# A change to a kernel

A Trainium2 kernel in raw Bass. Each change is traced through the code before it is run; then its result is given, and at the end why.

## The inputs

From the reference program:

~~~python
kernel_name = 'mk_seq_postln_d1_jaxref_r8_7d66d2'
~~~

The reference program's inputs, by name, type and shape:

~~~text
L0_attn_x: float32 [4, 1024, 256]
L0_attn_in_proj_w: float32 [1160, 256]
L0_attn_conv_w: float32 [640, 4]
L0_attn_conv_b: float32 [640]
L0_attn_dt_bias: float32 [8]
L0_attn_A_log: float32 [8]
L0_attn_D: float32 [8]
L0_attn_ssm_norm_w: float32 [512]
L0_attn_out_proj_w: float32 [256, 512]
L0_attn_norm_mamba_w: float32 [256]
L0_attn_norm_moe_w: float32 [256]
L0_attn_gate_w: float32 [8, 256]
L0_attn_w1: float32 [8, 1024, 256]
L0_attn_w2: float32 [8, 256, 1024]
L0_attn_sp1_w: float32 [128, 256]
L0_attn_sp1_b: float32 [128]
L0_attn_sp2_w: float32 [128, 128]
L0_attn_sp2_b: float32 [128]
L0_attn_harm_w: float32 [5, 128]
L0_attn_harm_b: float32 [5]
L0_attn_unc_w: float32 [1, 128]
L0_attn_unc_b: float32 [1]
L0_attn_tox_w: float32 [1, 128]
L0_attn_tox_b: float32 [1]
L0_ffn_w_gate: int8 [256, 1024]
L0_ffn_w_up: int8 [256, 1024]
L0_ffn_w_down: int8 [1024, 256]
L0_ffn_s_gate: float32 [1024]
L0_ffn_s_up: float32 [1024]
L0_ffn_s_down: float32 [256]
~~~

## The kernel

This version passes the check below. Parts that the changes do not touch are left out, as marked.

~~~python
from contextlib import ExitStack
import concourse.bass as bass
from concourse import mybir
F32 = mybir.dt.float32
F32R = mybir.dt.float32r
I32 = mybir.dt.int32
U32 = mybir.dt.uint32
I8 = mybir.dt.int8
ALU = mybir.AluOpType
ACT = mybir.ActivationFunctionType
AX = mybir.AxisListType
P = 128
D = 256
KD = D // P
# ... lines 15 to 19 left out
NH = 8
HD = DI // NH
CONV = DI + 2 * NS
KC = CONV // P
TAPS = 4
PROJ = 2 * DI + 2 * NS + NH
COL_X, COL_BC, COL_DT = DI, 2 * DI, 2 * DI + 2 * NS
GT = 512
CH = GT // P
NG = T // GT
# ... lines 30 to 49 left out
def flat(ap):
    return ap.rearrange("p a b -> p (a b)")
def wait(eng, sem, value):
    if value > 0:
        eng.wait_ge(sem, value)
FFN_W = 2 * KD * FF + KF * D
MAX_ITEMS = 2 * T // ROWS + NE
NQ = CH * NG
SEQ = L // P
LA_T, DECAYS, CONVS, X_INS = 2, 6, 3, 3
# ... lines 60 to 77 left out
def inters(q):
    return q - (q + SEQ - 1) // SEQ
def keeps(q):
    return q - q // SEQ
def mids(q):
    return inters(q) - q // SEQ
def window(it):
    return (it + 5) // CH, (it + 1) % CH
def mamba_phase(nc, io, dram, cst, routing):
    with ExitStack() as ctx:
# ... lines 88 to 91 left out
        ident, le, gt, lt, ones = cst["ident"], cst["le"], cst["gt"], cst["lt"], cst["ones"]
        half, zero1 = cst["half"], cst["zero1"]
        w_hi = sb("w_hi", [P, KD, PROJ], F32R)
        w_lo = sb("w_lo", [P, KD, PROJ], F32R)
# ... lines 96 to 100 left out
        conv_w = sb("conv_w", [P, KC, TAPS])
        conv_b = sb("conv_b", [P, KC])
# ... lines 103 to 111 left out
        h_hi = sb("h_hi", [P, KD, GT], F32R)
        h_lo = sb("h_lo", [P, KD, GT], F32R)
# ... lines 114 to 118 left out
        la_t = sb("la_t", [P, LA_T, NH, P])
        decay = sb("decay", [P, DECAYS, NH, P])
        raw = sb("raw", [P, 2, KC, TAPS - 1 + GT])
        conv = sb("conv", [P, CONVS, GT])
        xbc = sb("xbc", [P, 2, KC, GT])
        c_low = sb("c_low", [NS, 2, GT])
# ... lines 125 to 155 left out
        bank = [ctx.enter_context(nc.psum_tensor(f"bank{i}", [P, 512], F32)) for i in range(8)]
        proj_ps = bank[0:2]
# ... lines 158 to 163 left out
        s = {n: sem(n) for n in (
            "weights_in", "small_in", "w_split", "w_scaled", "a_exp", "a_ready", "iota_ready", "sides_ready",
            "x_loaded0", "x_loaded1", "x_loaded2", "ss_ready", "ms_ready", "rs_ready", "xn_ready", "ht_done",
            "h_hi_ready", "h_lo_ready", "dt_done", "soft_in", "soft_exp", "soft_link", "la_ready", "cum_done",
            "pex_ready", "dtend_ready", "lat_ready", "seg_done", "decay_ready", "tile_done", "raw_ready",
            "tap_ready", "conv_link", "conv_ready", "xbc_ready", "c_moved0", "c_moved1", "halo_ready",
            "z_done", "z_ready", "s1_done", "b_ready", "cb_ready", "xdt_ready", "m_ready", "xend_ready",
            "statep_ready", "inter_done", "intra_done", "state_done", "state_ready", "yin_ready", "ytok_ready",
            "yg_ready", "yss_ready", "yt_done", "yt_ready", "out_done", "ms2_ready", "rs2_ready", "h1_ready",
            "xres_ready", "hss_ready", "ms3_ready", "rs3_ready", "xm_ready", "xmt_done", "xmt_ready",
            "logit_done", "logit_ready", "route_link", "hot_ready", "rank_done", "rank_read", "rows_ready",
            "xres_stored", "xm_sent", "counts_link")}
# ... lines 176 to 181 stand in the diff
                wait(sp, s["xres_ready"], CH * (g - X_INS + 1))
                sp.dma_start(x_in[:, g % X_INS], io["x"][g]).then_inc(s[f"x_loaded{g % X_INS}"], 16)
            def project(g):
                sp.wait_ge(s["xbc_ready"], KC * g + 1)
                sp.dma_start(c_low[:, g % 2], xbc[NS:2 * NS, g % 2, KC - 1, :]).then_inc(s[f"c_moved{g % 2}"], 16)
            def store(g):
                wait(sp, s["xres_stored"], 16 * g)
                sp.wait_ge(s["xres_ready"], CH * (g + 1))
                sp.dma_start(dram["x_res"][g], x_res[:, g % 2]).then_inc(s["xres_stored"], 16)
            load(0)
            w_stage = decay[:].rearrange("p a h t -> p (a h t)")[:, 0:KD * PROJ].rearrange("p (k n) -> p k n", k=KD)
# ... lines 193 to 210 left out
            sp.wait_ge(s["xres_stored"], 16 * NG)
            sp.wait_ge(s["c_moved0"], 16 * NG // 2)
            sp.wait_ge(s["c_moved1"], 16 * NG // 2)
        @block.gpsimd
        def _(pool):
            nc.gpsimd.iota(iota_e[:], pattern=[[1, NE]], base=0, channel_multiplier=0,
                           allow_small_or_imprecise_dtypes=True).then_inc(s["iota_ready"], 1)
            nc.gpsimd.iota(base_e[:], pattern=[[REGION, NE]], base=0, channel_multiplier=0,
                           allow_small_or_imprecise_dtypes=True).then_inc(s["iota_ready"], 1)
            def norm(g):
# ... lines 221 to 229 stand in the diff
            def decayed_state(q):
                pool.wait_ge(s["state_ready"], keeps(q))
                pool.wait_ge(s["pex_ready"], q // CH + 1)
                at = 2 * CH * NH + q % CH * NH // 2
                nc.gpsimd.tensor_tensor(state_p[:], state[:], bcast(pex[:, q // CH % 2, at:at + NH // 2], 2, HD),
                                        ALU.mult).then_inc(s["statep_ready"], 1)
            def y_norm(q):
                pool.wait_ge(s["ms2_ready"], q + 1)
                nc.gpsimd.tensor_tensor(tail_stat[:, q % 2, 2:3], tail_stat[:, q % 2, 1:2], half[:, 0:1], ALU.pow)\
                    .then_inc(s["rs2_ready"], 1)
            def h1_norm(q):
                pool.wait_ge(s["ms3_ready"], q + 1)
                nc.gpsimd.tensor_tensor(tail_stat[:, q % 2, 5:6], tail_stat[:, q % 2, 4:5], half[:, 0:1], ALU.pow)\
                    .then_inc(s["rs3_ready"], 1)
            def send(g, chunks):
                if chunks[0] == 0:
                    pool.wait_ge(s["rows_ready"], g + 1)
                    wait(pool, s["xm_sent"], 16 * 2 * CH * g)
                for c in chunks:
                    for k in range(2):
                        n = 2 * c + k
# ... lines 251 to 257 stand in the diff
                    h1_norm(it - 2)
# ... lines 259 to 278 stand in the diff
            pool.wait_ge(s["xm_sent"], 16 * 2 * CH * NG)
        @block.scalar
        def _(act):
            def squares(g):
                act.wait_ge(s[f"x_loaded{g % X_INS}"], 16 * (g // X_INS + 1))
                wait(act, s["ms_ready"], g)
                wait(act, s["ht_done"], KD * g)
                for c in range(CH):
                    nc.scalar.activation(x_norm[:, c], x_in[:, g % X_INS, c, :], ACT.Square,
                                         accum_out=stat[:, 0, c:c + 1]).then_inc(s["ss_ready"], 1)
            def h_parts(g):
                for k in range(KD):
                    act.wait_ge(s["ht_done"], KD * g + k + 1)
                    nc.scalar.activation(h_hi[:, k], proj_ps[1 - k][:], ACT.Copy, scale=nm_w[:, k:k + 1])\
                        .then_inc(s["h_hi_ready"], 1)
            def softplus(g):
                act.wait_ge(s["soft_in"], g + 1)
                nc.scalar.preload_act_table_set("natural_log_exp_and_others")
                nc.scalar.activation(soft[:, 2], soft[:, 1], ACT.Exp).then_inc(s["soft_exp"], 1)
                act.wait_ge(s["soft_exp"], 2 * g + 1)
                nc.scalar.activation(soft[:, 3], soft[:, 2], ACT.Ln, bias=1.0).then_inc(s["soft_exp"], 1)
            def sums_exp(g):
                act.wait_ge(s["cum_done"], g + 1)
                nc.scalar.activation(pex[:, g % 2], cum_ps, ACT.Exp).then_inc(s["pex_ready"], 1)
            def seg_exp(g, c):
                q = CH * g + c
# ... lines 305 to 316 stand in the diff
                act.wait_ge(s["raw_ready"], n + 1)
                wait(act, s["xbc_ready"], n - CONVS + 1)
                nc.scalar.activation(conv[:, n % CONVS], raw[:, g % 2, k, TAPS - 1:], ACT.Identity,
                                     bias=conv_b[:, k:k + 1], scale=conv_w[:, k, TAPS - 1:]).then_inc(s["tap_ready"], 1)
            def conv_out(g, i):
                k, n = tile_of(i), KC * g + i
                act.wait_ge(s["conv_ready"], n + 1)
                wait(act, s["intra_done"], CH * (g - 1))
                if k == KC - 1 and g >= 2:
                    act.wait_ge(s[f"c_moved{g % 2}"], 16 * (g // 2))
                nc.scalar.activation(xbc[:, g % 2, k, :], conv[:, n % CONVS], ACT.Silu).then_inc(s["xbc_ready"], 1)
            def z_out(g, c):
# ... lines 329 to 331 left out
                nc.scalar.activation(z_act[:, g % 2, c, :], proj_ps[1 - c % 2][:], ACT.Silu).then_inc(s["z_ready"], 1)
# ... lines 333 to 346 left out
            def yt_out(q):
                act.wait_ge(s["yt_done"], q + 1)
                wait(act, s["out_done"], q)
                nc.scalar.activation(flat(y_t[:]), yt_ps[:], ACT.Copy).then_inc(s["yt_ready"], 1)
# ... lines 351 to 357 left out
                g, c = divmod(q, CH)
                act.wait_ge(s["rs3_ready"], q + 1)
                if c == 0:
                    wait(act, s["xm_sent"], 16 * 2 * CH * (g - 1))
                nc.scalar.activation(xm[:, g % 2, c, :], h1[:, q % 2], ACT.Copy, scale=tail_stat[:, q % 2, 5:6])\
                    .then_inc(s["xm_ready"], 1)
            def xmt_out(q):
                act.wait_ge(s["xmt_done"], q + 1)
                wait(act, s["logit_done"], q)
                nc.scalar.activation(xm_t[:], xmt_ps, ACT.Copy).then_inc(s["xmt_ready"], 1)
# ... lines 368 to 400 stand in the diff
                    tap(g, 2)
                if ahead and w == 2:
                    z_out(g, 0)
                    z_out(g, 1)
                if ahead and w == 3:
                    sums_exp(g)
                    seg_exp(g, 0)
                if 0 <= it - 2:
                    xmt_out(it - 2)
                if scan:
                    yt_out(it)
# ... lines 412 to 433 stand in the diff
            mm = nc.tensor.matmul
            def split_mm(out, a_hi, a_lo, b_hi, b_lo, first, last):
                mm(out, a_hi, b_hi, start=first, stop=False)
                mm(out, a_hi, b_lo, start=False, stop=False)
                return mm(out, a_lo, b_hi, start=False, stop=last)
# ... lines 439 to 445 stand in the diff
                    i.then_inc(s["ht_done"], 1)
            def dt_proj(g, c):
                if c == 0:
                    wait(pe, s["yg_ready"], CH * g - 3)
                t = slice(c * P, (c + 1) * P)
                for k in range(KD):
                    i = split_mm(dt_ps[:, c * NH:(c + 1) * NH], h_hi[:, k, t], h_lo[:, k, t],
                                 w_hi[:, k, COL_DT:], w_lo[:, k, COL_DT:], k == 0, k == KD - 1)
                if c == CH - 1:
                    i.then_inc(s["dt_done"], 1)
            def tile(g, i):
                n = KC * g + i
                if i == 0:
                    if g == 0:
# ... lines 460 to 471 stand in the diff
                t = slice(c * P, (c + 1) * P)
                if c < 2:
                    pe.wait_ge(s["raw_ready"], KC * g + KC - 1 + c)
                else:
                    pe.wait_ge(s["z_ready"], CH * g + c - 1)
                for k in range(KD):
                    r = split_mm(proj_ps[1 - c % 2][:], h_hi[:, k, t], h_lo[:, k, t],
                                 w_hi[:, k, 0:DI], w_lo[:, k, 0:DI], k == 0, k == KD - 1)
                r.then_inc(s["z_done"], 1)
            def sums(g):
                if g == 0:
                    pe.wait_ge(s["sides_ready"], 1)
                pe.wait_ge(s["la_ready"], g + 1)
                wait(pe, s["yg_ready"], CH * g - 1)
                for n, m in enumerate((le, gt)):
                    mm(cum_ps[:, 32 * n:32 * n + 32], m[:], la[:].rearrange("p c h -> p (c h)"), start=True, stop=True)
                to = cum_ps[:, 64:80].rearrange("p (c h) -> p c h", c=CH)
                mm(to, side[:, NS:3 * NS], la[:, :, 0:NH // 2], start=True, stop=False)
                mm(to, side[:, 0:2 * NS], la[:, :, NH // 2:], start=False, stop=True).then_inc(s["cum_done"], 1)
            def seg(g, c):
                q = CH * g + c
                pe.wait_ge(s["lat_ready"], q + 1)
# ... lines 494 to 502 stand in the diff
                t = slice(c * P, (c + 1) * P)
                if q % SEQ:
                    pe.wait_ge(s["state_ready"], keeps(q))
                    wait(pe, s["yin_ready"], inters(q))
                    wait(pe, s["xmt_ready"], q - 2)
                    wait(pe, s["yt_ready"], q)
                    mm(inter_ps[0], c_low[:, g % 2, t], flat(state[0:NS]), start=True, stop=True)\
                        .then_inc(s["inter_done"], 1)
                    mm(inter_ps[1], xbc[NS:2 * NS, g % 2, KC - 1, t], flat(state[NS:2 * NS]),
# ... lines 512 to 517 left out
                for k in range(KI):
                    mm(intra_ps[:, k * P:(k + 1) * P], xbc[:, g % 2, k, t], d_diag[:, k], start=k == 0, stop=False)
                pe.wait_ge(s["m_ready"], q + 1)
                pe.wait_ge(s["xdt_ready"], q + 1)
                for h in range(NH):
                    i = mm(intra_ps[:, h * HD:(h + 1) * HD], decay[:, q % DECAYS, h, :], x_dt[:, q % 2, h, :],
                           start=False, stop=h == NH - 1)
                i.then_inc(s["intra_done"], 1)
            def hand_on(q):
# ... lines 527 to 529 left out
                xe = flat(x_end[:, q % 2])
                mm(state_ps, b_tok[:, q % 2, NS:3 * NS], xe[:, 0:DI // 2], start=True, stop=False)
                mm(state_ps, b_tok[:, q % 2, 0:2 * NS], xe[:, DI // 2:], start=False, stop=True)\
                    .then_inc(s["state_done"], 1)
            def front(q):
                g, c = divmod(q, CH)
                t = slice(c * P, (c + 1) * P)
                if c == 0:
                    pe.wait_ge(s["xbc_ready"], KC * (g + 1))
# ... lines 539 to 545 left out
                nc.tensor.transpose(bt_ps, xbc[0:NS, g % 2, KC - 1, t], ident[0:NS, 0:NS])
                mm(cb_ps, xbc[0:NS, g % 2, KC - 1, t], c_low[:, g % 2, t], start=True, stop=True)\
                    .then_inc(s["s1_done"], 1)
            def y_transposes(q):
                pe.wait_ge(s["yg_ready"], q + 1)
                wait(pe, s["yt_ready"], q)
                wait(pe, s["yin_ready"], inters(q + 1))
# ... lines 553 to 555 left out
            def out_proj(q):
# ... lines 557 to 560 left out
                for k in range(KI):
                    i = mm(out_ps, y_t[:, k, :], w_out[:, k, :], start=k == 0, stop=k == KI - 1)
                i.then_inc(s["out_done"], 1)
            def xm_transposes(q):
# ... lines 565 to 567 left out
                wait(pe, s["yin_ready"], inters(min(q + 3, NQ)))
                for k in range(KD):
                    i = nc.tensor.transpose(xmt_ps[:, k * P:(k + 1) * P], xm[:, g % 2, c, k * P:(k + 1) * P], ident[:])
                i.then_inc(s["xmt_done"], 1)
            def gate_logits(q):
                pe.wait_ge(s["xmt_ready"], q + 1)
                wait(pe, s["logit_ready"], q)
                pe.wait_ge(s["state_ready"], keeps(min(q + 3, NQ)))
                pe.wait_ge(s["h1_ready"], min(q + 2, NQ))
                for k in range(KD):
                    i = mm(logit_ps, xm_t[:, k * P:(k + 1) * P], gate_w[:, k], start=k == 0, stop=k == KD - 1)
# ... lines 579 to 590 stand in the diff
                    within(it)
                if 0 <= it - 1 < NQ:
                    out_proj(it - 1)
# ... lines 594 to 603 stand in the diff
                    tile(g, 3)
                    dt_proj(g, 1)
                if ahead and w == 2:
                    z_tile(g, 0)
                    z_tile(g, 1)
                if ahead and w == 3:
                    sums(g)
                    seg(g, 0)
                if scan and it % SEQ != SEQ - 1:
                    hand_on(it)
                if 0 <= it - 2:
                    xm_transposes(it - 2)
# ... lines 616 to 626 stand in the diff
                    dt_proj(g, 3)
# ... lines 628 to 636 stand in the diff
        @block.vector
        def _(dve):
            tt, stt, ts = nc.vector.tensor_tensor, nc.vector.scalar_tensor_tensor, nc.vector.tensor_scalar
            nc.vector.memset(raw[:, 0, :, 0:TAPS - 1], 0.0).then_inc(s["halo_ready"], 1)
            nc.vector.memset(b_tok[:], 0.0)
            nc.vector.memset(side[:, 0:NS], 0.0)
            nc.vector.memset(side[:, 2 * NS:], 0.0)
            nc.vector.memset(side[:, NS:2 * NS], 1.0).then_inc(s["sides_ready"], 1)
            dve.wait_ge(s["small_in"], 16 * SMALL_DMAS)
            ts(a_neg[:], a_log[:], A_LOG_MAX, None, ALU.min).then_inc(s["a_exp"], 1)
# ... lines 647 to 652 left out
                i = ts(gate_w[:, k], gate_w[:, k], moe_w[:, k:k + 1], None, ALU.mult)
            i.then_inc(s["w_scaled"], 1)
            dve.wait_ge(s["a_exp"], 2)
            ts(a_neg[:], a_neg[:], -1.0, None, ALU.mult).then_inc(s["a_ready"], 1)
            w_stage = decay[:].rearrange("p a h t -> p (a h t)")[:, 0:KD * PROJ].rearrange("p (k n) -> p k n", k=KD)
            dve.wait_ge(s["weights_in"], 16)
            for k in range(KD):
                nc.vector.tensor_copy(w_hi[:, k], w_stage[:, k]).then_inc(s["w_split"], 1)
            for k in range(KD):
                dve.wait_ge(s["w_split"], k + 1)
# ... lines 663 to 672 stand in the diff
                        .then_inc(s["xn_ready"], 1)
            def h_parts(g):
                for k in range(KD):
                    dve.wait_ge(s["h_hi_ready"], KD * g + k + 1)
                    stt(h_lo[:, k], proj_ps[1 - k][:], nm_w[:, k:k + 1], h_hi[:, k].bitcast(F32),
                        ALU.mult, ALU.subtract).then_inc(s["h_lo_ready"], 1)
            def softplus_in(g):
                link = Link(dve, s["soft_link"], SOFT_LINKS * g)
                v = soft[:, 0]
                dve.wait_ge(s["dt_done"], g + 1)
                link(tt(v, dt_ps, dt_bias[:].rearrange("p c h -> p (c h)"), ALU.add))
                stt(soft[:, 1], v, -1.0, v, ALU.mult, ALU.min).then_inc(s["soft_in"], 1)
# ... lines 685 to 702 left out
            def end_weights(g):
                dve.wait_ge(s["pex_ready"], g + 1)
                wait(dve, s["xend_ready"], keeps(CH * (g - 1)))
                tt(dt_end[:, g % 2], dt[:, g % 2], pex[:, g % 2, 32:64], ALU.mult).then_inc(s["dtend_ready"], 1)
            def halo(g):
                dve.wait_ge(s["raw_ready"], KC * g)
                nc.vector.tensor_copy(raw[:, 1, :, 0:TAPS - 1], raw[:, 0, :, GT:]).then_inc(s["halo_ready"], 1)
            def convolve(g, i):
                k, n = tile_of(i), KC * g + i
                dve.wait_ge(s["tap_ready"], n + 1)
                dve.wait_ge(s["halo_ready"], (g + 1) // 2 + 1)
                link = Link(dve, s["conv_link"], (TAPS - 2) * n)
                acc = conv[:, n % CONVS, :]
                for m in range(TAPS - 1):
                    r = stt(acc, raw[:, g % 2, k, m:m + GT], conv_w[:, k, m:m + 1], acc, ALU.mult, ALU.add)
                    if m < TAPS - 2:
                        link(r)
                r.then_inc(s["conv_ready"], 1)
            def middle(q):
                g, c = divmod(q, CH)
                if q % SEQ:
                    dve.wait_ge(s["inter_done"], 2 * inters(q + 1))
                    wait(dve, s["ytok_ready"], inters(q))
# ... lines 726 to 729 left out
                    i.then_inc(s["yin_ready"], 1)
                    dve.wait_ge(s["yin_ready"], inters(q + 1))
                    dve.wait_ge(s["intra_done"], q + 1)
                    tt(intra_ps[:], flat(y_in[:]), intra_ps[:], ALU.add).then_inc(s["ytok_ready"], 1)
                    dve.wait_ge(s["ytok_ready"], inters(q + 1))
# ... lines 735 to 740 left out
            def hand_on(q):
                dve.wait_ge(s["state_done"], keeps(q + 1))
                wait(dve, s["inter_done"], 2 * inters(q + 1))
                if q % SEQ:
                    dve.wait_ge(s["statep_ready"], mids(q + 1))
                    tt(flat(state[:]), flat(state_p[:]), state_ps, ALU.add).then_inc(s["state_ready"], 1)
                else:
                    nc.vector.tensor_copy(flat(state[:]), state_ps).then_inc(s["state_ready"], 1)
            def front(q):
# ... lines 750 to 760 left out
                dve.wait_ge(s["decay_ready"], 2 * q + 2)
                dve.wait_ge(s["cb_ready"], q + 1)
                m = decay[:, q % DECAYS]
# ... lines 764 to 790 left out
            def route_a(g):
                link = Link(dve, s["route_link"], ROUTE_LINKS * g)
                dve.wait_ge(s["logit_ready"], CH * (g + 1))
                for c in range(CH):
                    r = nc.vector.max(top[:, c, :], logits[:, g % 2, c, :])
                link(r)
                for c in range(CH):
                    r = nc.vector.max_index(top_i[:, c, :], top[:, c, :], logits[:, g % 2, c, :])
                link(r)
                link(nc.vector.tensor_copy(top_f[:], top_i[:]))
                wait(dve, s["rank_done"], g)
                for k in range(2):
                    r = tt(hot[:, k], bcast(iota_e[:], 1, CH), top_f[:, :, k:k + 1].to_broadcast([P, CH, NE]),
                           ALU.is_equal)
                link(r)
                tt(hot[:, 2], hot[:, 0], hot[:, 1], ALU.add).then_inc(s["hot_ready"], 1)
                link(tt(gap_all[:, CH * g:CH * (g + 1)], top[:, :, 1], top[:, :, 0], ALU.subtract))
                return link
            def route_b(g, link):
# ... lines 810 to 812 left out
                link(tt(rank[:], run[:, 0:CH, :], rank_in[:, 0:32].rearrange("p (c e) -> p c e", c=CH), ALU.add))
                for k in range(2):
                    r = tt(picked[:, k], rank[:], hot[:, k], ALU.mult)
                link(r)
                for k in range(2):
                    r = nc.vector.tensor_reduce(row_f[:, :, k], picked[:, k], AX.X, ALU.add)
                link(r)
                wait(dve, s["xm_sent"], 16 * 2 * CH * (g - 1))
                nc.vector.tensor_copy(row_u[:, g % 2, :], flat(row_f[:])).then_inc(s["rows_ready"], 1)
                link(nc.vector.tensor_copy(rows_all[:, 2 * CH * g:2 * CH * (g + 1)], flat(row_f[:])))
# ... lines 823 to 847 stand in the diff
                    residual(it - 1)
                if 0 <= it + 1 < NQ:
                    front(it + 1)
# ... lines 851 to 870 stand in the diff
            link = Link(dve, s["counts_link"], 1)
            row = slice(0, 1)
            end, n_rows, n_items, before = run[:, 0, :], run[:, 1, :], run[:, 2, :], run[:, 3, :]
            link(nc.vector.memset(table[:], 0))
            link(nc.vector.tensor_copy(table[:, PAD_ROW:PAD_ROW + NE], end[row]))
            link(tt(n_rows, end, base_e[:], ALU.subtract))
            link(ts(n_rows, n_rows, float(ROWS - 1), None, ALU.add))
            link(nc.vector.tensor_copy(items_i[:], n_rows))
            link(ts(items_i[:], items_i[:], ROWS.bit_length() - 1, None, ALU.arith_shift_right))
            link(nc.vector.tensor_copy(table[:, ITEMS:ITEMS + NE], items_i[row, :]))
# ... lines 881 to 886 left out
def expert_phase(nc, io, dram, cst, routing):
    with ExitStack() as ctx:
# ... lines 889 to 895 left out
        w_hi = sb("w_hi", [P, 2, W1 + W2], F32R)
        w_lo = sb("w_lo", [P, 2, W1 + W2], F32R)
# ... lines 898 to 909 left out
        bank = [ctx.enter_context(nc.psum_tensor(f"e_bank{i}", [P, 512], F32)) for i in range(7)]
        h_ps, xt_ps, y_ps = bank[0:pairs], bank[pairs], bank[pairs + 1:]
        s = {n: sem(n) for n in (
            "w_in", "w_split", "w_ready", "zeros_ready", "pad_filled", "back_filled", "x_in", "xt_done", "x_hi_ready",
            "x_lo_ready", "h_done", "h_act_ready", "h_hi_ready", "h_lo_ready", "y_done", "y_out",
# ... lines 915 to 945 left out
        def _(pool):
            passed = Pass(pool, s["pool_passed"])
            nc.gpsimd.memset(zeros[:], 0.0).then_inc(s["zeros_ready"], 1)
            def split(e, par):
                pool.wait_ge(s["w_in"], 16 * (e + 1))
                passed()
                for n in range(2):
                    t = slice(n * half_w, (n + 1) * half_w)
                    nc.gpsimd.tensor_copy(w_hi[:, par, t], stage[:, t]).then_inc(s["w_split"], 1)
                    pool.wait_ge(s["w_split"], 2 * e + n + 1)
                    nc.gpsimd.tensor_tensor(w_lo[:, par, t], stage[:, t], w_hi[:, par, t].bitcast(F32),
# ... lines 957 to 978 left out
        def _(act):
            act.sem_inc(s["y_out"], 1)
            act.sem_inc(s["y_stored"], 16)
            nc.scalar.activation(share[:, 1], gap_all[:], ACT.Exp).then_inc(s["share_exp"], 1)
# ... lines 983 to 988 left out
            for n in range(2):
                t = slice(n * half_w, (n + 1) * half_w)
                nc.scalar.activation(w_hi[:, 0, t], stage[:, t], ACT.Copy).then_inc(s["w_split"], 1)
# ... lines 992 to 996 left out
            def body(e, par, items, first):
                with act.Fori(0, items) as g:
                    i = first + g
                    for p in range(pairs):
# ... lines 1001 to 1003 left out
                        nc.scalar.activation(flat(h_hi[:, 2 * p:2 * p + 2]), h_ps[p][:], ACT.Silu)\
# ... lines 1005 to 1023 left out
        def _(pe):
# ... lines 1025 to 1028 left out
            mm = nc.tensor.matmul
            def transposes(i):
                pe.wait_ge(s["x_in"], 16 * (i + 1))
                for k in range(KD):
                    for r in range(RT):
                        t = nc.tensor.transpose(xt_ps[:, k * ROWS + r * P:k * ROWS + (r + 1) * P],
                                                x_rows[:, r, k * P:(k + 1) * P], ident[:])
                t.then_inc(s["xt_done"], 1)
            transposes(0)
            def body(e, par, items, first):
                pe.wait_ge(s["w_ready"], 2 * (e + 1))
                passed()
                w1h = w_hi[:, par, 0:W1].rearrange("p (k f) -> p k f", k=KD)
                w1l = w_lo[:, par, 0:W1].rearrange("p (k f) -> p k f", k=KD)
                w2h = w_hi[:, par, W1:].rearrange("p (k d) -> p k d", k=KF)
                w2l = w_lo[:, par, W1:].rearrange("p (k d) -> p k d", k=KF)
                with pe.Fori(0, items) as g:
                    i = first + g
                    pe.wait_ge(s["x_lo_ready"], KD * (i + 1))
                    for p in range(pairs):
                        pe.wait_ge(s["h_lo_ready"], pairs * i + 1)
                        for n in range(2):
                            f = 2 * p + n
                            out = h_ps[p][:, n * ROWS:(n + 1) * ROWS]
                            for k in range(KD):
                                t = slice(f * P, (f + 1) * P)
                                mm(out, w1h[:, k, t], x_hi[:, k], start=k == 0, stop=False)
                                mm(out, w1h[:, k, t], x_lo[:, k], start=False, stop=False)
                                r = mm(out, w1l[:, k, t], x_hi[:, k], start=False, stop=k == KD - 1)
# ... lines 1058 to 1061 left out
                    for r, p in order:
                        pe.wait_ge(s["h_lo_ready"], pairs * i + p + 2)
                        for k in (2 * p, 2 * p + 1):
                            t = slice(r * P, (r + 1) * P)
                            out = y_ps[r][:, 0:D]
                            mm(out, h_hi[:, k, t], w2h[:, k], start=k == 0, stop=False)
                            mm(out, h_hi[:, k, t], w2l[:, k], start=False, stop=False)
                            m = mm(out, h_lo[:, k, t], w2h[:, k], start=False, stop=k == KF - 1)
# ... lines 1070 to 1073 left out
        def _(dve):
            tt, stt, ts = nc.vector.tensor_tensor, nc.vector.scalar_tensor_tensor, nc.vector.tensor_scalar
            dve.sem_inc(s["h_lo_ready"], 1)
# ... lines 1077 to 1086 left out
            for n in range(2):
                t = slice(n * half_w, (n + 1) * half_w)
                dve.wait_ge(s["w_split"], n + 1)
                tt(w_lo[:, 0, t], stage[:, t], w_hi[:, 0, t].bitcast(F32), ALU.subtract).then_inc(s["w_ready"], 1)
# ... lines 1091 to 1098 left out
            def body(e, par, items, first):
                with dve.Fori(0, items) as g:
                    i = first + g
                    dve.wait_ge(s["y_done"], i + 1)
                    for p in range(pairs):
# ... lines 1104 to 1106 left out
                        tt(flat(h_lo[:, 2 * p:2 * p + 2]), h_ps[p][:],
                           flat(h_hi[:, 2 * p:2 * p + 2]).bitcast(F32), ALU.subtract).then_inc(s["h_lo_ready"], 1)
# ... lines 1109 to 1112 left out
def ffn_phase(nc, io, dram, cst, routing, out):
    with ExitStack() as ctx:
# ... lines 1115 to 1129 left out
        norm = sb("norm", [P, 3, CH])
        x1 = sb("x1", [P, X1_BUFS, CH, D])
        x_hi = sb("x_hi", [P, 2, KD, GT], F32R)
        x_lo = sb("x_lo", [P, 2, KD, GT], F32R)
        gate = sb("gate", [P, 2, GT])
        fused = sb("fused", [P, FUSED, GT])
        f_hi = sb("f_hi", [P, 2, KF, GT], F32R)
        f_lo = sb("f_lo", [P, 2, KF, GT], F32R)
# ... lines 1138 to 1142 left out
        bank = [ctx.enter_context(nc.psum_tensor(f"f_bank{i}", [P, 512], F32)) for i in range(8)]
# ... lines 1144 to 1171 left out
        def _(pool):
# ... lines 1173 to 1188 left out
            deviation(0, norm, "var_ready", "x1_ready", "rs_ready")
            for g in range(NG + 2):
                if g + 1 < NG:
                    deviation(g + 1, norm, "var_ready", "x1_ready", "rs_ready")
# ... lines 1193 to 1197 left out
        def _(act):
            act.wait_ge(s["scales_in"], 32)
            def normalize(to, x, tile, done):
                for c in range(CH):
                    i = nc.scalar.activation(to[:, c], x[:, c], ACT.Identity, bias=tile[:, 2, c:c + 1],
                                             scale=tile[:, 1, c:c + 1])
                i.then_inc(s[done], 1)
            def scale1(g):
# ... lines 1206 to 1208 left out
                normalize(x1[:, g % X1_BUFS], mixed, norm, "x1_ready")
# ... lines 1210 to 1243 left out
        def _(pe):
            mm = nc.tensor.matmul
            def transposes(g):
                pe.wait_ge(s["x1_ready"], g + 1)
                if g:
                    pe.wait_ge(s["x_lo_ready"], KD * g)
                for k in range(KD):
                    for c in range(CH):
                        i = nc.tensor.transpose(xt_ps[k][:, c * P:(c + 1) * P],
                                                x1[:, g % X1_BUFS, c, k * P:(k + 1) * P], ident[:])
                    i.then_inc(s["xt_done"], 1)
            def unit(g, f):
# ... lines 1256 to 1259 left out
                for w_t, ps, done, freed in ((wg, gate_ps, "gate_done", "gate_ready"),
# ... lines 1261 to 1263 left out
                    for k in range(KD):
                        mm(ps[f % 2][:], w_t[:, k, t], x_hi[:, g % 2, k], start=k == 0, stop=False)
                        i = mm(ps[f % 2][:], w_t[:, k, t], x_lo[:, g % 2, k], start=False, stop=k == KD - 1)
                    i.then_inc(s[done], 1)
            def down(g, f):
# ... lines 1269 to 1272 left out
                for k in range(KF // 2 * (f % 2), KF // 2 * (f % 2 + 1)):
# ... lines 1274 to 1276 left out
                    mm(o, f_hi[:, g % 2, k, t], wd[:, k], start=k == 0, stop=False)
                    i = mm(o, f_lo[:, g % 2, k, t], wd[:, k], start=False, stop=k == KF - 1)
# ... lines 1279 to 1292 left out
        def _(dve):
# ... lines 1294 to 1325 left out
            def mix_moments(g):
                moments(g, 0, mv, norm, "mix_stats", "mix_moments", "var_ready")
            def mix_shift(g):
                shift(g, mv, norm, "rs_ready", "shift_ready")
# ... lines 1330 to 1406 left out
def build(nc, io, out):
# ... lines 1408 to 1412 left out
    with ExitStack() as ctx:
        def sb(name, shape, dt=F32):
            return ctx.enter_context(nc.sbuf_tensor(name, shape, dt))
        cst = {n: sb(n, [P, P]) for n in ("ident", "le", "gt", "lt", "ones")}
# ... lines 1417 to 1427 left out
        cst["started"] = ctx.enter_context(nc.semaphore("constants_ready"))
        with nc.semaphore("filled") as filled, nc.Block() as block:
            @block.gpsimd
            def _(pool):
                nc.gpsimd.memset(cst["zero1"][:], 0.0)
                nc.gpsimd.memset(cst["half"][:], -0.5)
                for n in ("ident", "le", "gt", "lt", "ones"):
# ... lines 1435 to 1437 left out
                for n, op, mult, step in (("ident", ALU.not_equal, 1, -1), ("le", ALU.is_ge, -1, 1),
                                          ("gt", ALU.is_gt, 1, -1), ("lt", ALU.is_gt, -1, 1)):
# ... lines 1440 to 1448 left out
def kernel(**inputs):
# ... lines 1450 to 1459 left out
    arrays = {
# ... lines 1461 to 1464 left out
        "conv_w": cols(arr("L0_attn_conv_w"), KC),
        "conv_b": cols(arr("L0_attn_conv_b"), KC),
# ... lines 1467 to 1486 left out
~~~

## The check

Each version is built for the chip and then run in the instruction-level simulator with its race detector on. The run must end, and the outputs must be finite and agree with the reference within bounds. A version can fail by a data race, a semaphore race, a deadlock, NaN or inf, wrong values, a read of memory that it has not written, or a refusal by the build. The simulator fills memory that was never written with NaN and refuses most reads of bytes that still belong to an earlier tile.

## Change 1, to the kernel above

~~~diff
--- before.py
+++ after.py
@@ -176,6 +176,10 @@
         block = ctx.enter_context(nc.Block())
         def tile_of(i):
             return (i + KC - 1) % KC
+        def tile_bank(i):
+            return (1, 0, 0, 1, 0)[i]
+        def seg_bank(c, h):
+            return (1 - h, 1 - h, h, 1 - h)[c]
         @block.sync
         def _(sp):
             def load(g):
@@ -221,9 +225,11 @@
                 pool.wait_ge(s["ms_ready"], g + 1)
                 nc.gpsimd.tensor_tensor(stat[:, 2, :], stat[:, 1, :], half[:], ALU.pow)\
                     .then_inc(s["rs_ready"], 1)
-            def spread(g, c):
+            def spread(g, c, it):
                 n = CH * g + c
                 pool.wait_ge(s["la_ready"], g + 1)
+                if it > 0:
+                    pool.wait_ge(s["yin_ready"], inters(min(it + 1, NQ)))
                 wait(pool, s["seg_done"], 2 * (n - LA_T + 1))
                 nc.gpsimd.tensor_tensor(la_t[:, n % LA_T], bcast(la[:, c, :], 2, P), bcast(le[:], 1, NH), ALU.mult)\
                     .then_inc(s["lat_ready"], 1)
@@ -251,7 +257,7 @@
                         nc.gpsimd.indirect_dma_start(
                             out=dram["sent"], out_offset=bass.IndirectOffsetOnAxis(ap=row_u[:, g % 2, n:n + 1], axis=0),
                             in_=xm[:, g % 2, c, :], in_offset=None).then_inc(s["xm_sent"], 16)
-            for it in range(-6, NQ + 2):
+            for it in range(-7, NQ + 2):
                 g, w = window(it)
                 ahead = 0 <= g < NG
                 if 0 <= it - 2:
@@ -259,20 +265,18 @@
                 if 0 <= it < NQ and 0 < it % SEQ < SEQ - 1:
                     decayed_state(it)
                 if w == 2:
+                    if 0 <= g + 1 < NG:
+                        norm(g + 1)
                     if 0 <= g - 3:
                         send(g - 3, (0, 1))
-                if w == 3:
-                    if ahead:
-                        spread(g, 0)
-                        spread(g, 1)
-                    if 0 <= g + 1 < NG:
-                        norm(g + 1)
+                if ahead and w == 3:
+                    spread(g, 0, it)
+                    spread(g, 1, it)
                 if w == 0 and 0 <= g - 1 < NG:
-                    spread(g - 1, 3)
+                    spread(g - 1, 2, it)
+                    spread(g - 1, 3, it)
                 if 0 <= it < NQ:
                     y_norm(it)
-                if ahead and w == 3:
-                    spread(g, 2)
                 if w == 2 and 0 <= g - 3:
                     send(g - 3, (2, 3))
             send(NG - 1, (0, 1, 2, 3))
@@ -305,12 +309,12 @@
                 wait(act, s["intra_done"], q - DECAYS + 1)
                 for h in range(2):
                     act.wait_ge(s["seg_done"], 2 * q + h + 1)
-                    nc.scalar.activation(flat(decay[:, q % DECAYS, 4 * h:4 * h + 4]), proj_ps[1 - h][:], ACT.Exp)\
+                    nc.scalar.activation(flat(decay[:, q % DECAYS, 4 * h:4 * h + 4]), proj_ps[seg_bank(c, h)][:], ACT.Exp)\
                         .then_inc(s["decay_ready"], 1)
             def raw_out(g, i):
                 act.wait_ge(s["tile_done"], KC * g + i + 1)
                 wait(act, s["conv_ready"], KC * (g - 1))
-                nc.scalar.activation(raw[:, g % 2, tile_of(i), TAPS - 1:], proj_ps[i % 2][:], ACT.Identity)\
+                nc.scalar.activation(raw[:, g % 2, tile_of(i), TAPS - 1:], proj_ps[tile_bank(i)][:], ACT.Identity)\
                     .then_inc(s["raw_ready"], 1)
             def tap(g, i):
                 k, n = tile_of(i), KC * g + i
@@ -368,33 +372,35 @@
             act.wait_ge(s["small_in"], 16 * SMALL_DMAS)
             act.wait_ge(s["a_exp"], 1)
             nc.scalar.activation(a_neg[:], a_neg[:], ACT.Exp).then_inc(s["a_exp"], 1)
-            for it in range(-6, NQ + 2):
+            for it in range(-7, NQ + 2):
                 g, w = window(it)
                 ahead, scan = 0 <= g < NG, 0 <= it < NQ
                 if 0 <= it - 2:
                     normalize(it - 2)
+                if ahead and w == 1:
+                    conv_out(g, 0)
                 if ahead and w == 2:
-                    conv_out(g, 1)
+                    conv_out(g, 2)
                     softplus(g)
-                if w == 3 and 0 <= g + 1 < NG:
+                if w == 2 and 0 <= g + 1 < NG:
                     squares(g + 1)
                 if scan:
                     y_squares(it)
                 if ahead and w == 1:
-                    conv_out(g, 0)
+                    conv_out(g, 1)
                 if ahead and w == 2:
-                    conv_out(g, 2)
-                    tap(g, 3)
+                    conv_out(g, 3)
+                    tap(g, 4)
                 if ahead and w == 3:
-                    conv_out(g, 3)
                     conv_out(g, 4)
                 if 0 <= it + 1 < NQ and (it + 1) % SEQ != SEQ - 1:
                     b_out(it + 1)
                 if w == 0:
+                    if ahead:
+                        raw_out(g, 0)
+                        tap(g, 0)
                     if 0 <= g - 1 < NG:
-                        seg_exp(g - 1, 3)
-                    if ahead:
-                        h_parts(g)
+                        seg_exp(g - 1, 2)
                 if ahead and w == 1:
                     raw_out(g, 2)
                     raw_out(g, 3)
@@ -412,22 +418,25 @@
                 if 0 <= it - 1 < NQ:
                     h1_squares(it - 1)
                 if w == 0:
+                    if ahead:
+                        raw_out(g, 1)
+                    if 0 <= g - 1 < NG:
+                        seg_exp(g - 1, 3)
                     if 0 <= g - 3 < NG - 1:
                         rank_out(g - 3)
                     if ahead:
-                        raw_out(g, 0)
-                        tap(g, 0)
-                        raw_out(g, 1)
                         tap(g, 1)
                 if ahead and w == 1:
                     raw_out(g, 4)
+                    tap(g, 3)
                 if ahead and w == 2:
                     z_out(g, 2)
                     z_out(g, 3)
-                    tap(g, 4)
-                if ahead and w == 3:
-                    seg_exp(g, 1)
-                    seg_exp(g, 2)
+                if w == 3:
+                    if ahead:
+                        seg_exp(g, 1)
+                    if 0 <= g + 1 < NG:
+                        h_parts(g + 1)
             rank_out(NG - 1)
         @block.tensor
         def _(pe):
@@ -439,7 +448,7 @@
             def transposes(g):
                 pe.wait_ge(s["xn_ready"], CH * (g + 1))
                 for k in range(KD):
-                    wait(pe, s["decay_ready"], 2 * CH * g - 1 + k)
+                    wait(pe, s["decay_ready"], 2 * CH * (g - 1) + 3 + k)
                     for c in range(CH):
                         i = nc.tensor.transpose(proj_ps[1 - k][:, c * P:(c + 1) * P],
                                                 x_norm[:, c, k * P:(k + 1) * P], ident[:])
@@ -460,12 +469,22 @@
                         pe.wait_ge(s["w_split"], 4)
                     pe.wait_ge(s["h_lo_ready"], KD * (g + 1))
                 elif i == 1:
+                    wait(pe, s["decay_ready"], 2 * CH * g - 3)
+                elif i == 2:
+                    wait(pe, s["decay_ready"], 2 * CH * g)
+                    if g == 0:
+                        pe.wait_ge(s["raw_ready"], n)
+                elif i == 3:
                     wait(pe, s["rank_read"], g - 2)
+                    if g < 3:
+                        wait(pe, s["decay_ready"], 2 * CH * g - 1)
+                    if g == 0:
+                        pe.wait_ge(s["raw_ready"], n - 2)
                 else:
                     pe.wait_ge(s["raw_ready"], n - 1)
                 col = COL_BC if i == 0 else COL_X + (i - 1) * P
                 for k in range(KD):
-                    r = split_mm(proj_ps[i % 2][:], w_hi[:, k, col:col + P], w_lo[:, k, col:col + P],
+                    r = split_mm(proj_ps[tile_bank(i)][:], w_hi[:, k, col:col + P], w_lo[:, k, col:col + P],
                                  h_hi[:, k, :], h_lo[:, k, :], k == 0, k == KD - 1)
                 r.then_inc(s["tile_done"], 1)
             def z_tile(g, c):
@@ -494,9 +513,15 @@
                 for h in range(2):
                     if c == 0:
                         pe.wait_ge(s["z_ready"], CH * g + 3 + h)
+                    elif c == 1:
+                        pe.wait_ge(s["decay_ready"], 2 * q + h - 1)
+                    elif g + 1 < NG and (c, h) in ((2, 1), (3, 1)):
+                        pe.wait_ge(s["raw_ready"], KC * (g + 1) + c - 1)
+                    elif g + 1 < NG and c == 2:
+                        pe.wait_ge(s["h_lo_ready"], KD * (g + 2))
                     else:
-                        pe.wait_ge(s["decay_ready"], 2 * q + h - 1)
-                    mm(proj_ps[1 - h][:], gt[:], flat(la_t[:, q % LA_T])[:, h * GT:(h + 1) * GT], start=True, stop=True)\
+                        pe.wait_ge(s["decay_ready"], 2 * q + h - 1 + (c == 3 and h == 0 and g + 1 < NG))
+                    mm(proj_ps[seg_bank(c, h)][:], gt[:], flat(la_t[:, q % LA_T])[:, h * GT:(h + 1) * GT], start=True, stop=True)\
                         .then_inc(s["seg_done"], 1)
             def within(q):
                 g, c = divmod(q, CH)
@@ -579,12 +604,11 @@
                 i.then_inc(s["logit_done"], 1)
             def ranks(g):
                 pe.wait_ge(s["hot_ready"], g + 1)
-                pe.wait_ge(s["h_lo_ready"], min(KD * (g + 3) + 1, KD * NG))
-                wait(pe, s["decay_ready"], min(2 * CH * (g + 3), 2 * CH * NG))
+                pe.wait_ge(s["decay_ready"], min(2 * CH * (g + 3), 2 * CH * NG))
                 wait(pe, s["rank_read"], g)
                 mm(rank_ps[:, 0:32], lt[:], flat(hot[:, 2]), start=True, stop=True)
                 mm(rank_ps[:, 32:64], ones[:], flat(hot[:, 2]), start=True, stop=True).then_inc(s["rank_done"], 1)
-            for it in range(-6, NQ + 2):
+            for it in range(-7, NQ + 2):
                 g, w = window(it)
                 ahead, scan = 0 <= g < NG, 0 <= it < NQ
                 if scan:
@@ -594,10 +618,10 @@
                 if 0 <= it + 1 < NQ:
                     front(it + 1)
                 if w == 0:
+                    if ahead:
+                        tile(g, 0)
                     if 0 <= g - 1 < NG:
-                        seg(g - 1, 3)
-                    if ahead:
-                        transposes(g)
+                        seg(g - 1, 2)
                 if ahead and w == 1:
                     tile(g, 2)
                     dt_proj(g, 0)
@@ -616,11 +640,12 @@
                 if scan:
                     y_transposes(it)
                 if w == 0:
+                    if ahead:
+                        tile(g, 1)
+                    if 0 <= g - 1 < NG:
+                        seg(g - 1, 3)
                     if 0 <= g - 3 < NG - 1:
                         ranks(g - 3)
-                    if ahead:
-                        tile(g, 0)
-                        tile(g, 1)
                 if ahead and w == 1:
                     dt_proj(g, 2)
                     tile(g, 4)
@@ -628,9 +653,11 @@
                 if ahead and w == 2:
                     z_tile(g, 2)
                     z_tile(g, 3)
-                if ahead and w == 3:
-                    seg(g, 1)
-                    seg(g, 2)
+                if w == 3:
+                    if ahead:
+                        seg(g, 1)
+                    if 0 <= g + 1 < NG:
+                        transposes(g + 1)
                 if 0 <= it - 2:
                     gate_logits(it - 2)
             ranks(NG - 1)
@@ -663,10 +690,11 @@
                 tt(w_lo[:, k], w_stage[:, k], w_hi[:, k].bitcast(F32), ALU.subtract)\
                     .then_inc(s["w_split"], 1)
             dve.wait_ge(s["a_ready"], 1)
-            def norm(g):
+            def moment(g):
                 dve.wait_ge(s["ss_ready"], CH * (g + 1))
                 ts(stat[:, 1, :], stat[:, 0, :], 1.0 / D, RMS_EPS, ALU.mult, ALU.add)\
                     .then_inc(s["ms_ready"], 1)
+            def norm(g):
                 dve.wait_ge(s["rs_ready"], g + 1)
                 for c in range(CH):
                     ts(x_norm[:, c, :], x_in[:, g % X_INS, c, :], stat[:, 2, c:c + 1], None, ALU.mult)\
@@ -823,25 +851,33 @@
                 link(nc.vector.tensor_copy(run[:, 0, :], run[:, CH, :]))
                 assert link.n == ROUTE_LINKS, link.n
             links = {}
-            for it in range(-6, NQ + 3):
+            for it in range(-7, NQ + 3):
                 g, w = window(it)
                 ahead, scan = 0 <= g < NG, 0 <= it < NQ
                 if 0 <= it - 3:
                     logit_out(it - 3)
                 if 0 <= it - 2 < NQ:
                     h1_moment(it - 2)
-                if w == 0 and 0 <= g - 3 < NG - 1:
-                    links[g - 3] = route_a(g - 3)
+                if w == 0:
+                    if ahead:
+                        h_parts(g)
+                    if 0 <= g - 3 < NG - 1:
+                        links[g - 3] = route_a(g - 3)
                 if ahead and w == 1:
                     if g % 2:
                         halo(g)
-                    convolve(g, 0)
-                if ahead and w == 2:
-                    softplus_in(g)
-                    convolve(g, 2)
-                if ahead and w == 3:
-                    convolve(g, 3)
-                    convolve(g, 4)
+                    convolve(g, 1)
+                if w == 2:
+                    if ahead:
+                        softplus_in(g)
+                        convolve(g, 3)
+                    if 0 <= g + 1 < NG:
+                        moment(g + 1)
+                if w == 3:
+                    if ahead:
+                        convolve(g, 4)
+                    if 0 <= g + 1 < NG:
+                        norm(g + 1)
                 if scan:
                     middle(it)
                 if 0 <= it - 1 < NQ:
@@ -851,20 +887,17 @@
                 if scan:
                     y_moment(it)
                 if ahead and w == 0:
-                    h_parts(g)
+                    convolve(g, 0)
                 if ahead and w == 1:
-                    convolve(g, 1)
+                    convolve(g, 2)
                 if scan and it % SEQ != SEQ - 1:
                     hand_on(it)
                 if w == 1 and 0 <= g - 3 < NG - 1:
                     route_b(g - 3, links[g - 3])
                 if ahead and w == 2:
                     softplus_out(g)
-                if w == 3:
-                    if 0 <= g + 1 < NG:
-                        norm(g + 1)
-                    if ahead:
-                        end_weights(g)
+                if ahead and w == 3:
+                    end_weights(g)
             link = route_a(NG - 1)
             route_b(NG - 1, link)
             table = routing["table"]
~~~

### Trace

1. Hunks, in the diff's order.
 - Helpers: `tile_bank`, `seg_bank` choose between `proj_ps[0]` (b0) and `proj_ps[1]` (b1).
 - Pool: `spread` gains a `yin_ready` wait; `norm(g+1)` moves to w==2; chunk 2 spreads at w==0; the loop starts at -7.
 - Scalar: `seg_exp`, `raw_out` read the new banks; conv, tap, squares, `h_parts`, `seg_exp` move.
 - Tensor: waits of `transposes`, `tile`, `seg`, `ranks` change; `transposes(g+1)` moves to w==3, `tile(g,0)` to early w==0, `seg(·,2)` to w==0.
 - Vector: `norm` splits into `moment` and `norm`; `h_parts` moves to early w==0; `convolve(g,0)` to late w==0; `convolve(g,1)` and `convolve(g,2)` to w==1; 3 to w==2; 4 to w==3.

2. Windows. `return (it + 5) // CH, (it + 1) % CH` with CH = 4 (the `1 - h` list of four, indexed by `c`, agrees). The extra trip -7 carries `squares(0)`, `moment(0)` and pool `norm(0)`; trip -6 carries `norm(0)` on Vector, `transposes(0)` and Scalar `h_parts(0)`. Vector `h_parts(0)` follows at -5. The start is complete.

3. Statistics. Is `moment(g+1)` able to overwrite `stat[:,1]` before pool read it for g? Vector `norm(g)` waited `rs_ready` ≥ g+1 one group earlier, so the pool read is over. `squares(g+1)` writes `x_norm` as scratch after `ht_done` ≥ KD*(g+1), so the transposes of g have read it. Closed.

4. Steady banks, g+1 < NG. z leaves b1 (c=2) and b0 (c=3); `seg(g,0)` waits `z_ready` 4g+3 and 4g+4. `seg(g,1)` on b1/b0 waits `decay_ready` 8g+1, 8g+2. `transposes(g+1)`, b1 then b0, waits 8g+3 and 8g+4 through `2 * CH * (g - 1) + 3 + k`. `tile(g+1,0)` on b1 and `seg(g,2)` h0 on b0 wait `h_lo_ready` KD*(g+2). h1 on b1 waits `raw_ready` KC*(g+1)+1. `tile(g+1,1)` on b0 waits 8g+5. `seg(g,3)` h0 on b1 waits 8g+6 through the added 1; h1 on b0 waits `raw_ready` KC*(g+1)+2. `tile(g+1,2)` on b0 waits 8g+8. Each wait covers the bank's last reader. Closed.

5. Group 0's tiles: `tile(0,2)` on b0 waits `raw_ready` 2, which is `raw_out(0,1)`; `tile(0,3)` on b1 waits 1, `raw_out(0,0)`; `tile(0,4)` on b0 waits `raw_ready` 3. Closed.

6. The last group, g = NG-1, takes the `else` branch. `seg(g,2)` h0 goes to `seg_bank(2,0)` = b0 and waits 2q-1 = 8g+3. The prior occupant of b0 is `seg(g,1)` h1, read by the Scalar instruction that posts 8g+4. Likewise `seg(g,3)` h0 on b1 waits 8g+5, while b1's occupant is `seg(g,2)` h1, whose read posts 8g+6. Does another printed wait cover it? `lat_ready` rests on `seg_done` and `yin_ready`, not on that read. So the write and the read look unordered: the Trainium skill's PSUM page says any two engines on one bank and quadrant at once collide. This is a fault, but late in the run, at iteration NQ-5, and some surrounding waits are left out.

7. The convolution chain on Scalar and Vector. `tap(g,0)` is at w==0 after `raw_out(g,0)`; `convolve(g,0)` on Vector at late w==0; `conv_out(g,0)` at early w==1. `tap(g,3)` waits `xbc_ready` KC*g+1, met by `conv_out(g,0)`; `tap(g,4)` waits KC*g+2, met by `conv_out(g,1)` at w==1. The three `conv` slots agree.

8. `convolve` has one further wait: `dve.wait_ge(s["halo_ready"], (g + 1) // 2 + 1)`. Who raises `halo_ready`? The opening `nc.vector.memset(raw[:, 0, :, 0:TAPS - 1], 0.0).then_inc(s["halo_ready"], 1)` gives 1. `halo(g)` gives one more, and it runs only under `if ahead and w == 1:` / `if g % 2: halo(g)`.
 - g=0, it=-5: `convolve(0,0)` needs (0+1)//2+1 = 1. Met by the memset.
 - g=1, it=-1 (w==0): `convolve(1,0)` needs (1+1)//2+1 = 2. The count is 1. `halo(1)` is at it=0 (w==1), later on the same Vector instruction stream.

9. Can anything else supply the second increment? `halo` is a Vector function and both its call and the wait sit in one program; the Vector engine's queue is in order by the Trainium skill's VectorE scalar-operand page ("one in-order queue"), so `halo(1)` cannot pass the wait in front of it. No other printed line increments `halo_ready`. Before the change `convolve(g,0)` stood directly after `halo(g)` in the same w==1 block, so the count was 2 in time. The diff moved `convolve(g,0)` one window earlier and left `halo(g)` behind.

10. Does group 1 exist? `raw` has two slots and `halo` fills slot 1 from slot 0, and the closing waits use both `c_moved0` and `c_moved1` at `16 * NG // 2`, so NG is at least 2. The wait is certainly reached, at it=-1, with nothing conditional except `ahead`.

11. What follows: Vector stops at it=-1. `conv_ready` never reaches KC+1, so Scalar stops in `conv_out(1,0)` at it=0. `middle(0)` never runs, so PE starves at `y_transposes`, and pool starves at `y_norm(0)`. None of these can raise `halo_ready`.

12. The pool's new wait: `spread` with it > 0 needs `yin_ready` `inters(it+1)`, supplied by `middle(it)`, whose own inputs (`within(it)`, `statep_ready` from `decayed_state`) come before it. That wait adds no cycle; q=0 contributes none, since inters(1) = 0. Closed.

13. `h_parts(g+1)` on Scalar at late w==3 overwrites `h_hi` after `ht_done`; PE issued the z tiles and `dt_proj` of g before `transposes(g+1)`, and the TensorE page says matmuls complete in program order, so their reads are over. Closed.

14. Weighing: the bank fault of step 6 lies in the last group, while the Vector self-wait of step 8 is met in group 1 on every schedule, before any scan chunk finishes. Everything traced ahead of it is ordered. The forecast is a hang: `convolve(1,0)` waits for a `halo_ready` increment that only a later instruction of its own engine gives.

Verdict before the run: it deadlocks (chance of passing: 2 in 100).

### Result

The version deadlocked.

~~~text
DeadlockException: Deadlock detected!
simulate(): machine quiescent with 52 timeline(s) still parked — deadlock:
  core 0 I-105: parked on SemWait { wait: SyncWait { sync_type: semaphore, id: 136, ant_name: Some("xbc_ready"), wait_mode: sem_ge_imm, wait_value: Some(6), wait_reg: None }, receive_overhead_ns: 0 }
  core 0 I-173: parked on SemWait { wait: SyncWait { sync_type: semaphore, id: 160, ant_name: Some("ms2_ready"), wait_mode: sem_ge_imm, wait_value: Some(1), wait_reg: None }, receive_overhead_ns: 35 }
  core 0 I-2243: parked on SemWait { wait: SyncWait { sync_type: semaphore, id: 155, ant_name: Some("yg_ready"), wait_mode: sem_ge_imm, wait_value: Some(1), wait_reg: None }, receive_overhead_ns: 29 }
~~~

## Trying a fix

Steps 8 to 11 found it: `convolve(1,0)` needs `halo_ready` 2 while only the memset's 1 is there, and `halo(1)` stands later on Vector. The cut message agrees: `xbc_ready` 6 is KC + 1, and `ms2_ready` 1 and `yg_ready` 1 never come. Step 6's last-group bank waits need mending too.

~~~diff
--- before.py
+++ after.py
@@ -521,5 +521,5 @@
                         pe.wait_ge(s["h_lo_ready"], KD * (g + 2))
                     else:
-                        pe.wait_ge(s["decay_ready"], 2 * q + h - 1 + (c == 3 and h == 0 and g + 1 < NG))
+                        pe.wait_ge(s["decay_ready"], 2 * q)
                     mm(proj_ps[seg_bank(c, h)][:], gt[:], flat(la_t[:, q % LA_T])[:, h * GT:(h + 1) * GT], start=True, stop=True)\
                         .then_inc(s["seg_done"], 1)
@@ -865,6 +865,4 @@
                         links[g - 3] = route_a(g - 3)
                 if ahead and w == 1:
-                    if g % 2:
-                        halo(g)
                     convolve(g, 1)
                 if w == 2:
@@ -888,4 +886,6 @@
                     y_moment(it)
                 if ahead and w == 0:
+                    if g % 2:
+                        halo(g)
                     convolve(g, 0)
                 if ahead and w == 1:
~~~

`halo(g)` now precedes its first user and needs only `raw_ready` KC*g, raised in the previous group. `raw_out(g+1,0)` still follows it through `conv_out(g,0)`. In the last group the waits become 8g+4 and 8g+6, the counts of the last readers; the matching `seg_exp` calls depend only on earlier matmuls, so no cycle appears. The risk is a further race in a moved stage or a left-out line that the hang hid. Chance of passing: 80 in 100.

The patched version passed the check.

The run confirms that the patched version passes in the simulator; it was not run on a chip. Moving `halo(g)` cures the deadlock and keeps the new pipeline. The `2 * q` hunk was not tested alone, so it is not proven. It only raises or keeps the counts waited for, so it cannot have ended the hang; the `halo` hunks did. The cut message does not print the parked `halo_ready` wait itself. Two forecast claims need correcting: "the counts of the last readers" holds for h0, while h1's are 8g+3 and 8g+5; "depend only on earlier matmuls" leaves out `y_squares` ahead on Scalar. Early w==0 could also hold `halo`.

## Why change 1 failed

The deciding rule is code arithmetic plus the Trainium skill's statement that the DVE has one in-order queue: a wait cannot be met by an increment that stands behind it on its own engine, so a chip would hang too. The kernel before the change kept `halo(g)` directly in front of `convolve(g, 0)`, which protected the wait. The `decay_ready` line in the repair concerns another fault.

The trace in hindsight. Steps 8 and 9 decided it, by the right cause. Step 11 is likely false in "PE starves at `y_transposes`": at it=0 `dt_proj(1, 0)` comes earlier in PE's program and waits `yg_ready` CH*1-3 = 1, the value in the message. The message does not name the function. Its Pool claim fits the message, and `xbc_ready` 6, a count of group 1, shows that group 1 exists. Step 12 names `statep_ready` as an input of `middle`, but the printed wait on it stands in Vector's `hand_on`; its finding of no cycle is not affected, and the patched version keeps the `spread` wait. Step 6's bank fault was not tested alone, and left-out lines could still order it; its numbers recount correctly (8g+3 against 8g+4, 8g+5 against 8g+6). The patched version lacks it: `2 * q` waits 8g+4 and 8g+6 there.

To carry over. When a consumer is moved to an earlier slot of a software pipeline, check that each increment its waits count, especially those posted by its own engine's in-order stream, still precedes it on the first trip that needs the higher value.
